# A raw-engine fused transformer block: software-pipelined causal attention over 16 batches, followed by a mixture-of-experts feed-forward over 64 token tiles

A Trainium2 kernel in raw Bass, reviewed for correctness before it was run.

## The reference

~~~python
import numpy as np
import jax
import jax.numpy as jnp
def _softmax(x, axis=-1):
    return jax.nn.softmax(x, axis=axis)
def _gelu(x):
    return jax.nn.gelu(x, approximate=True)
def _silu(x):
    return jax.nn.silu(x)
def _sigmoid(x):
    return jax.nn.sigmoid(x)
def _layernorm(x, axis=-1, eps=1e-05):
    m = jnp.mean(x, axis=axis, keepdims=True)
    v = jnp.var(x, axis=axis, keepdims=True)
    return (x - m) / jnp.sqrt(v + eps)
def _scatter_add(tgt, idx, src, axis=0):
    return tgt.at[idx].add(src)
def _segment_sum(src, seg, n):
    return jax.ops.segment_sum(src, seg, n)
kernel_name = 'mk_sandwich_d1_jaxref_r8_130b8c'
def setup_inputs(seed: int=0):
    np.random.seed(seed)
    _w = jnp.asarray
    def _L0_attn_setup():
        import jax, jax.numpy as jnp
        import numpy as np
        import math
        B, T, C, NH = (4, 256, 128, 16)
        HS = C // NH
        def rope_cache(dim, max_pos):
            half = dim // 2
            inv_freq = 1.0 / 10000.0 ** (jnp.arange(half, dtype=jnp.float32) * 2.0 / dim)
            ang = jnp.arange(max_pos, dtype=jnp.float32)[:, None] * inv_freq[None, :]
            return (jnp.cos(ang), jnp.sin(ang))
        def apply_rope(x, cos, sin):
            x0 = x[..., 0::2]
            x1 = x[..., 1::2]
            c = cos[None, None, :, :]
            s = sin[None, None, :, :]
            r0 = x0 * c - x1 * s
            r1 = x0 * s + x1 * c
            return jnp.stack([r0, r1], axis=-1).reshape(x.shape)
        key = jax.random.key(seed)
        ks = jax.random.split(key, 5)
        sc = 1.0 / math.sqrt(C)
        return {'x': jax.random.normal(ks[0], (B, T, C), jnp.float32), 'Wq': jax.random.normal(ks[1], (C, C), jnp.float32) * sc, 'bq': jnp.zeros((C,), jnp.float32), 'Wk': jax.random.normal(ks[2], (C, C), jnp.float32) * sc, 'bk': jnp.zeros((C,), jnp.float32), 'Wv': jax.random.normal(ks[3], (C, C), jnp.float32) * sc, 'bv': jnp.zeros((C,), jnp.float32), 'Wp': jax.random.normal(ks[4], (C, C), jnp.float32) * sc, 'bp': jnp.zeros((C,), jnp.float32)}
    _L0_attn_in = _L0_attn_setup()
    def _L0_ffn_setup():
        import jax, jax.numpy as jnp
        import numpy as np
        DIM = 128
        INTER = 176
        N_EXPERTS = 16
        TOPK = 2
        N_SHARED = 2
        SHARED_INTER = N_SHARED * INTER
        ROUTE_SCALE = 1.0
        key = jax.random.key(seed)
        ks = jax.random.split(key, 16)
        s = 0.02
        return {'x': jax.random.normal(ks[0], (2, 256, DIM), dtype=jnp.float32), 'gate_w': jax.random.normal(ks[1], (DIM, N_EXPERTS), dtype=jnp.float32) * s, 'gate_b': jnp.zeros((N_EXPERTS,), dtype=jnp.float32), 'w1': jax.random.normal(ks[2], (N_EXPERTS, DIM, INTER), dtype=jnp.float32) * s, 'b1': jnp.zeros((N_EXPERTS, INTER), dtype=jnp.float32), 'w3': jax.random.normal(ks[3], (N_EXPERTS, DIM, INTER), dtype=jnp.float32) * s, 'b3': jnp.zeros((N_EXPERTS, INTER), dtype=jnp.float32), 'w2': jax.random.normal(ks[4], (N_EXPERTS, INTER, DIM), dtype=jnp.float32) * s, 'b2': jnp.zeros((N_EXPERTS, DIM), dtype=jnp.float32), 'sw1': jax.random.normal(ks[5], (DIM, SHARED_INTER), dtype=jnp.float32) * s, 'sb1': jax.random.normal(ks[6], (SHARED_INTER,), dtype=jnp.float32) * s, 'sw3': jax.random.normal(ks[7], (DIM, SHARED_INTER), dtype=jnp.float32) * s, 'sb3': jax.random.normal(ks[8], (SHARED_INTER,), dtype=jnp.float32) * s, 'sw2': jax.random.normal(ks[9], (SHARED_INTER, DIM), dtype=jnp.float32) * s, 'sb2': jax.random.normal(ks[10], (DIM,), dtype=jnp.float32) * s}
    _L0_ffn_in = _L0_ffn_setup()
    _d = {'L0_attn_x': _L0_attn_in['x'], 'L0_attn_Wq': _L0_attn_in['Wq'], 'L0_attn_bq': _L0_attn_in['bq'], 'L0_attn_Wk': _L0_attn_in['Wk'], 'L0_attn_bk': _L0_attn_in['bk'], 'L0_attn_Wv': _L0_attn_in['Wv'], 'L0_attn_bv': _L0_attn_in['bv'], 'L0_attn_Wp': _L0_attn_in['Wp'], 'L0_attn_bp': _L0_attn_in['bp'], 'L0_ffn_gate_w': _L0_ffn_in['gate_w'], 'L0_ffn_gate_b': _L0_ffn_in['gate_b'], 'L0_ffn_w1': _L0_ffn_in['w1'], 'L0_ffn_b1': _L0_ffn_in['b1'], 'L0_ffn_w3': _L0_ffn_in['w3'], 'L0_ffn_b3': _L0_ffn_in['b3'], 'L0_ffn_w2': _L0_ffn_in['w2'], 'L0_ffn_b2': _L0_ffn_in['b2'], 'L0_ffn_sw1': _L0_ffn_in['sw1'], 'L0_ffn_sb1': _L0_ffn_in['sb1'], 'L0_ffn_sw3': _L0_ffn_in['sw3'], 'L0_ffn_sb3': _L0_ffn_in['sb3'], 'L0_ffn_sw2': _L0_ffn_in['sw2'], 'L0_ffn_sb2': _L0_ffn_in['sb2']}
    _x0 = _d['L0_attn_x']
    _d['L0_attn_x'] = jax.random.normal(jax.random.fold_in(jax.random.key(seed), 1), (16, 512, 128), dtype=_x0.dtype)
    del _x0
    return _d
def reference(L0_attn_x, L0_attn_Wq, L0_attn_bq, L0_attn_Wk, L0_attn_bk, L0_attn_Wv, L0_attn_bv, L0_attn_Wp, L0_attn_bp, L0_ffn_gate_w, L0_ffn_gate_b, L0_ffn_w1, L0_ffn_b1, L0_ffn_w3, L0_ffn_b3, L0_ffn_w2, L0_ffn_b2, L0_ffn_sw1, L0_ffn_sb1, L0_ffn_sw3, L0_ffn_sb3, L0_ffn_sw2, L0_ffn_sb2):
    def _L0_attn_ref(x, Wq, bq, Wk, bk, Wv, bv, Wp, bp):
        import jax, jax.numpy as jnp
        import numpy as np
        import math
        B, T, C, NH = (4, 256, 128, 16)
        HS = C // NH
        def rope_cache(dim, max_pos):
            half = dim // 2
            inv_freq = 1.0 / 10000.0 ** (jnp.arange(half, dtype=jnp.float32) * 2.0 / dim)
            ang = jnp.arange(max_pos, dtype=jnp.float32)[:, None] * inv_freq[None, :]
            return (jnp.cos(ang), jnp.sin(ang))
        def apply_rope(x, cos, sin):
            x0 = x[..., 0::2]
            x1 = x[..., 1::2]
            c = cos[None, None, :, :]
            s = sin[None, None, :, :]
            r0 = x0 * c - x1 * s
            r1 = x0 * s + x1 * c
            return jnp.stack([r0, r1], axis=-1).reshape(x.shape)
        Bx, Tx, Cx = x.shape
        def split_heads(y):
            return y.reshape(Bx, Tx, NH, HS).transpose(0, 2, 1, 3)
        q = split_heads(x @ Wq + bq)
        k = split_heads(x @ Wk + bk)
        v = split_heads(x @ Wv + bv)
        cos, sin = rope_cache(HS, Tx)
        q = apply_rope(q, cos, sin)
        k = apply_rope(k, cos, sin)
        att = jnp.einsum('bhqd,bhkd->bhqk', q, k) * (1.0 / math.sqrt(HS))
        causal = jnp.tril(jnp.ones((Tx, Tx), bool))
        att = jnp.where(causal[None, None, :, :], att, jnp.float32(-10000000000.0))
        att = jax.nn.softmax(att, axis=-1)
        y = jnp.einsum('bhqk,bhkd->bhqd', att, v)
        y = y.transpose(0, 2, 1, 3).reshape(Bx, Tx, Cx)
        return y @ Wp + bp
    def _L0_ffn_ref(x, gate_w, gate_b, w1, b1, w3, b3, w2, b2, sw1, sb1, sw3, sb3, sw2, sb2):
        import jax, jax.numpy as jnp
        import numpy as np
        DIM = 128
        INTER = 176
        N_EXPERTS = 16
        TOPK = 2
        N_SHARED = 2
        SHARED_INTER = N_SHARED * INTER
        ROUTE_SCALE = 1.0
        shape = x.shape
        xf = x.reshape(-1, DIM)
        logits = xf @ gate_w + gate_b
        scores = jax.nn.softmax(logits.astype(jnp.float32), axis=-1)
        top_vals, top_idx = jax.lax.top_k(scores, TOPK)
        weights = (top_vals * ROUTE_SCALE).astype(x.dtype)
        cw = (jax.nn.one_hot(top_idx, N_EXPERTS, dtype=x.dtype) * weights[..., None]).sum(axis=1)
        h = jnp.einsum('td,edh->teh', xf, w1) + b1
        g = jnp.einsum('td,edh->teh', xf, w3) + b3
        a = jax.nn.silu(h) * g
        y = jnp.einsum('teh,ehd,te->td', a, w2, cw) + cw @ b2
        z = jax.nn.silu(xf @ sw1 + sb1) * (xf @ sw3 + sb3) @ sw2 + sb2
        return (y + z).reshape(shape)
    x = L0_attn_x
    x = x + _layernorm(_L0_attn_ref(_layernorm(x, axis=-1), L0_attn_Wq, L0_attn_bq, L0_attn_Wk, L0_attn_bk, L0_attn_Wv, L0_attn_bv, L0_attn_Wp, L0_attn_bp), axis=-1)
    x = x + _layernorm(_L0_ffn_ref(_layernorm(x, axis=-1), L0_ffn_gate_w, L0_ffn_gate_b, L0_ffn_w1, L0_ffn_b1, L0_ffn_w3, L0_ffn_b3, L0_ffn_w2, L0_ffn_b2, L0_ffn_sw1, L0_ffn_sb1, L0_ffn_sw3, L0_ffn_sb3, L0_ffn_sw2, L0_ffn_sb2), axis=-1)
    return x
_drawn_inputs = setup_inputs
def setup_inputs(seed=0):
    import zlib
    import numpy as np
    out = dict(_drawn_inputs(seed))
    spreads = {'L0_attn_bq': (0.0, 0.1),
     'L0_attn_bk': (0.0, 0.1),
     'L0_attn_bv': (0.0, 0.1),
     'L0_attn_bp': (0.0, 0.1),
     'L0_ffn_gate_b': (0.0, 0.1),
     'L0_ffn_b1': (0.0, 0.8),
     'L0_ffn_b3': (0.0, 0.8),
     'L0_ffn_b2': (0.0, 0.1)}
    factors = {'L0_ffn_w1': 2.796, 'L0_ffn_w3': 2.785, 'L0_ffn_sb1': 3.108, 'L0_ffn_sb3': 3.002}
    for name, (base, spread) in spreads.items():
        noise = np.random.default_rng([zlib.crc32(name.encode()), seed]).standard_normal(out[name].shape)
        drawn = base * np.exp(spread * noise) if base else spread * noise
        out[name] = jnp.asarray(drawn.astype(out[name].dtype))
    for name, factor in factors.items():
        out[name] = (out[name] * factor).astype(out[name].dtype)
    return out
~~~

## The kernel

A first version; none has passed the check yet.

The kernel computes the whole layer in one program with explicit semaphores. Each attention iteration overlaps three batches: layer norm, QKV and rotary for batch i+2, row maxima for batch i+1, and exponentials with value products for batch i. Queries, keys and negated maxima are split into three bf16 parts, so bf16 matmuls give near-fp32 scores and the maximum is subtracted inside the matmul. The feed-forward phase then streams 128-token tiles through 16 routed and two shared expert slices, building SiLU from tanh and the inverse deviation from a GpSimd power.

~~~python
from contextlib import ExitStack
import numpy as np
import concourse.bass as bass
from concourse import mybir
F32 = mybir.dt.float32
BF16 = mybir.dt.bfloat16
U32 = mybir.dt.uint32
ALU = mybir.AluOpType
ACT = mybir.ActivationFunctionType
AX = mybir.AxisListType
P = 128
NT = 4
NH, HS = 16, 8
HG = 4
NG = NH // HG
NPART = 3
ROWS = NPART * NPART * HS
SROWS = ROWS + NPART
NEG = -1e30
EPS = 1e-5
def free_ap(ap, dims, offset=0):
    return bass.AP(ap.tensor, ap.offset + offset, [list(ap.ap[0])] + [list(d) for d in dims])
class Steps:
    def __init__(self, sem, per):
        self.sem, self.per, self.k, self.base = sem, per, 0, 0
    def round(self, n):
        self.base, self.k = n * self.per, 0
    def did(self, instruction):
        self.k += 1
        instruction.then_inc(self.sem, 1)
    def value(self):
        return self.base + self.k
    def closed(self):
        assert self.k == self.per, (self.k, self.per)
def wait(eng, sem, value):
    if isinstance(value, int) and value <= 0:
        return
    eng.wait_ge(sem, value)
P1_UNITS = [(3, (0, 1)), (3, (2, 3)), (2, (0, 1)), (2, (2, 3)), (1, (0, 1, 2, 3)), (0, (0, 1, 2, 3))]
P2_UNITS = ([(0, (h,)) for h in range(HG)] + [(1, (h,)) for h in range(HG)]
            + [(2, (0, 1)), (2, (2, 3))] + [(3, (0, 1, 2, 3))])
END_UNITS = ["y_transposed", "projected", "x_transposed", "qkv_0", "qkv_1", "qk_transposed"]
P1_N = len(P1_UNITS) * NG
P2_N = len(P2_UNITS)
LN_STEPS = 2 * NT
Z_STEPS = 1 + LN_STEPS + NT - 1
def program(nc, x, Wq, bq, Wk, bk, Wv, bv, Wp, bp, gate_w, gate_b, w1, b1, w3, b3, w2, b2,
            sw1, sb1, sw3, sb3, sw2, sb2, cos, sin, out):
    B, T, C = x.shape
    E, _, INTER = w1.shape
    HALF = INTER // 2
    NE = E + sw1.shape[1] // INTER
    NTILES = B * NT
    assert T == NT * P and C == P and B % 2 == 0
    SCALE = 1.0 / float(np.sqrt(HS))
    ctx = ExitStack()
    with ctx:
        def sb(name, shape, dt=F32):
            return ctx.enter_context(nc.sbuf_tensor(name, shape, dt))
        def sem(name):
            return ctx.enter_context(nc.semaphore(name))
        x1 = nc.dram_tensor("x1_scratch", [B, T, C], F32, kind="Internal").ap()
        wide = [ctx.enter_context(nc.psum_tensor(f"wide{n}", [P, 2, 512], F32)) for n in range(2)]
        score = [ctx.enter_context(nc.psum_tensor(f"score{n}", [P, 512], F32)) for n in range(2)]
        heads_ps = ctx.enter_context(nc.psum_tensor("heads_ps", [P, 512], F32))
        misc = ctx.enter_context(nc.psum_tensor("misc", [P, 512], F32))
        ident = sb("ident", [P, P])
        identb = sb("identb", [P, P], BF16)
        maskneg = sb("maskneg", [P, P], BF16)
        cos_sb = sb("cos_sb", [P, NT, HS])
        sin_sb = sb("sin_sb", [P, NT, HS])
        wqkv = sb("wqkv", [P, 3 * P])
        wp = sb("wp", [P, P])
        bqkv_bc = sb("bqkv_bc", [P, 3 * P])
        bp_bc = sb("bp_bc", [P, P])
        xt = sb("xt", [P, NT, P])
        xr = sb("xr", [P, NT, P])
        st = sb("st", [P, NT, 6])
        mv = sb("mv", [P, NT, 2])
        rstd = sb("rstd", [P, NT])
        vareps = sb("vareps", [P, NT])
        mhalf = sb("mhalf", [P, NT])
        st2 = sb("st2", [P, NT, 6])
        mv2 = sb("mv2", [P, NT, 2])
        rstd2 = sb("rstd2", [P, NT])
        xn = sb("xn", [P, NT, P])
        xnT = sb("xnT", [P, NT * P])
        qk = sb("qk", [P, NT, 2 * P])
        ra = sb("ra", [P, NT, 2 * P])
        rb = sb("rb", [P, NT, 2 * P])
        rot = sb("rot", [P, NT, 2, P])
        rest = sb("rest", [P, 2, T])
        parts = sb("parts", [P, 2, NPART, T], BF16)
        qk4 = sb("qk4", [P, 4, NH, T], BF16)
        q4 = [qk4[0:96, n, :, :] for n in range(2)]
        k4 = [qk4[0:96, 2 + n, :, :] for n in range(2)]
        vext = [sb(f"vext{n}", [P, NT, NH, 32]) for n in range(2)]
        mx = sb("mx", [P, NH, NT])
        mrest = sb("mrest", [64, P])
        mparts = sb("mparts", [64, NPART, P], BF16)
        prob = [sb(f"prob{k}", [P, HG, T - k * P]) for k in range(NT)]
        oT = sb("oT", [P, T])
        rinv = sb("rinv", [P, NT, HG])
        y = sb("y", [P, NT, P])
        yT = sb("yT", [P, T])
        z = sb("z", [P, NT, P])
        weights_in = sem("weights_in")
        ident0 = sem("ident0")
        ident_ready = sem("ident_ready")
        filled = sem("filled")
        x_in = sem("x_in")
        xn_step = sem("xn_step")
        xn_ready = sem("xn_ready")
        x_vareps = sem("x_vareps")
        x_rstd = sem("x_rstd")
        z_vareps = sem("z_vareps")
        z_rstd = sem("z_rstd")
        f_var = sem("f_var")
        f_vareps = sem("f_vareps")
        f_rstd = sem("f_rstd")
        x_transposed = sem("x_transposed")
        xnT_ready = sem("xnT_ready")
        qkv_done = sem("qkv_done")
        v_ready = sem("v_ready")
        qk_biased = sem("qk_biased")
        rope_cos = sem("rope_cos")
        rope_sin = sem("rope_sin")
        rotated = sem("rotated")
        qk_transposed = sem("qk_transposed")
        part1_ready = sem("part1_ready")
        rest_ready = sem("rest_ready")
        part2_ready = sem("part2_ready")
        part3_ready = sem("part3_ready")
        shuffled = sem("shuffled")
        p1_scores = sem("p1_scores")
        p1_max = sem("p1_max")
        max_transposed = sem("max_transposed")
        m_step = sem("m_step")
        m_ready = sem("m_ready")
        m_in = sem("m_in")
        p2_scores = sem("p2_scores")
        exp_done = sem("exp_done")
        masked = sem("masked")
        pv_done = sem("pv_done")
        heads_copied = sem("heads_copied")
        heads_transposed = sem("heads_transposed")
        rinv_ready = sem("rinv_ready")
        y_ready = sem("y_ready")
        y_transposed = sem("y_transposed")
        yT_ready = sem("yT_ready")
        projected = sem("projected")
        xr_in = sem("xr_in")
        z_step = sem("z_step")
        z_ready = sem("z_ready")
        x1_ready = sem("x1_ready")
        x1_out = sem("x1_out")
        N_SHUFFLE = 2 * NPART * NPART * 16
        N_W = 9 * 16
        x_v = x.rearrange("b (t p) c -> b p t c", p=P)
        x1_v = x1.rearrange("b (t p) c -> b p t c", p=P)
        out_v = out.rearrange("b (t p) c -> b p t c", p=P)
        row = lambda a: a.rearrange("(o n) -> o n", o=1)
        def iterations(eng, body):
            body(-2, True, False, False)
            body(-1, True, True, False)
            body(0, True, True, True)
            body(1, True, True, True)
            with eng.Fori(1, B // 2 - 1) as pair:
                body(2 * pair, True, True, True, 0)
                body(2 * pair + 1, True, True, True, 1)
            body(B - 2, False, True, True)
            body(B - 1, False, False, True)
        def par(i, parity):
            return i % 2 if parity is None else parity
        block = ctx.enter_context(nc.Block())
        w13_sb = sb("w13_sb", [P, NE, 2 * INTER])
        w2_sb = sb("w2_sb", [HALF, NE, 2, P])
        b13_bc = free_ap(qk4[:].rearrange("p a h t -> p (a h t)").bitcast(F32), [[2 * INTER, NE], [1, 2 * INTER]])
        gw_sb = sb("gw_sb", [P, E])
        gb_bc = sb("gb_bc", [P, E])
        b2_sb = sb("b2_sb", [E, P])
        sb2_bc = sb("sb2_bc", [P, P])
        iota_e = sb("iota_e", [P, E])
        f_x = sb("f_x", [P, P])
        f_st = sb("f_st", [P, 6])
        f_mv = sb("f_mv", [P, 2])
        f_rs = sb("f_rs", [P, 1])
        f_xn = sb("f_xn", [P, P])
        f_xT = sb("f_xT", [P, P])
        lg = sb("lg", [P, E])
        nmx = sb("nmx", [P, 1])
        ex = sb("ex", [P, E])
        sume = sb("sume", [P, 1])
        rsum = sb("rsum", [P, 1])
        sc = sb("sc", [P, E])
        top = sb("top", [P, 8])
        topi = sb("topi", [P, 8], U32)
        topf = sb("topf", [P, 8])
        oh1 = sb("oh1", [P, E])
        cw = sb("cw", [P, E])
        cwT = sb("cwT", [E, P])
        cwh = sb("cwh", [P, NE])
        hb = [sb(f"hb{n}", [P, 2 * INTER]) for n in range(2)]
        th = [sb(f"th{n}", [P, INTER]) for n in range(2)]
        hs = [sb(f"hs{n}", [P, INTER]) for n in range(2)]
        aa = [sb(f"aa{n}", [P, INTER]) for n in range(2)]
        aT = [sb(f"aT{n}", [HALF, 2, P]) for n in range(2)]
        fz = sb("fz", [P, P])
        fo = [sb(f"fo{n}", [P, P]) for n in range(2)]
        f_fw = sem("f_fw")
        f_in = sem("f_in")
        f_step = sem("f_step")
        f_xn_ready = sem("f_xn_ready")
        f_tr = sem("f_tr")
        f_xT_ready = sem("f_xT_ready")
        f_logits = sem("f_logits")
        f_nmx = sem("f_nmx")
        f_exp = sem("f_exp")
        f_cw = sem("f_cw")
        f_cwtr = sem("f_cwtr")
        f_cwT = sem("f_cwT")
        f_hg = sem("f_hg")
        f_hb = sem("f_hb")
        f_th = sem("f_th")
        f_hs = sem("f_hs")
        f_a = sem("f_a")
        f_atr = sem("f_atr")
        f_aT = sem("f_aT")
        f_y = sem("f_y")
        f_z = sem("f_z")
        f_o = sem("f_o")
        f_out = sem("f_out")
        N_FW = 16 * 16
        @block.sync
        def _(sp):
            for w, s in ((wqkv[:, 0:P], Wq), (wqkv[:, P:2 * P], Wk), (wqkv[:, 2 * P:], Wv), (wp[:], Wp)):
                sp.dma_start(w, s).then_inc(weights_in, 16)
            for n, v in enumerate((bq, bk, bv)):
                sp.dma_start(bqkv_bc[:, n * P:(n + 1) * P], row(v).to_broadcast([P, P])).then_inc(weights_in, 16)
            sp.dma_start(bp_bc[:], row(bp).to_broadcast([P, P])).then_inc(weights_in, 16)
            sp.dma_start(cos_sb[:], cos).then_inc(weights_in, 16)
            sp.dma_start(sin_sb[:], sin).then_inc(weights_in, 16)
            def body(i, a1, p1, p2, parity=None):
                e = par(i, parity)
                if p2:
                    wait(sp, x1_ready, i)
                    sp.dma_start(xr[:], x_v[i]).then_inc(xr_in, 16)
                if a1:
                    wait(sp, xn_ready, i + 2)
                    sp.dma_start(xt[:], x_v[i + 2]).then_inc(x_in, 16)
                if p1:
                    sp.wait_ge(m_ready, i + 2)
                    for r in range(NPART):
                        sp.dma_start(q4[1 - e][ROWS + r:ROWS + r + 1, :, :], mparts[:, r, :]).then_inc(m_in, 16)
                if a1:
                    wait(sp, p2_scores, (i + 1) * P2_N * NG)
                    if isinstance(i, int) and i < 0:
                        sp.wait_ge(filled, 4)
                    sp.wait_ge(part1_ready, i + 3)
                    sp.wait_ge(part3_ready, i + 3)
                    for a in range(NPART):
                        for b in range(NPART):
                            r = (a * NPART + b) * HS
                            sp.dma_start(q4[e][r:r + HS, :, :], parts[:, 0, a, :]).then_inc(shuffled, 16)
                            sp.dma_start(k4[e][r:r + HS, :, :], parts[:, 1, b, :]).then_inc(shuffled, 16)
                if p2:
                    sp.wait_ge(x1_ready, i + 1)
                    sp.dma_start(x1_v[i], z[:]).then_inc(x1_out, 16)
            iterations(sp, body)
            sp.wait_ge(x1_out, B * 16)
            x1_t = x1.rearrange("b (t p) c -> (b t) p c", p=P)
            out_t = out.rearrange("b (t p) c -> (b t) p c", p=P)
            def tile(t, e):
                wait(sp, f_o, t)
                sp.dma_start(f_x[:], x1_t[t]).then_inc(f_in, 16)
                sp.wait_ge(f_o, t + 1)
                sp.dma_start(out_t[t], fo[e][:]).then_inc(f_out, 16)
            tile(0, 0)
            tile(1, 1)
            with sp.Fori(1, NTILES // 2) as pair:
                tile(2 * pair, 0)
                tile(2 * pair + 1, 1)
            sp.wait_ge(f_out, NTILES * 16)
        @block.gpsimd
        def _(pool):
            for m, s in ((ident, 0.0), (identb, 0.0), (maskneg, 0.0)):
                nc.gpsimd.memset(m[:], s).then_inc(ident0, 1)
            nc.gpsimd.memset(mhalf[:], -0.5).then_inc(ident0, 1)
            pool.wait_ge(ident0, 4)
            nc.gpsimd.affine_select(out=ident[:], in_=ident[:], compare_op=ALU.not_equal, fill=1.0, base=0,
                                    pattern=[[-1, P]], channel_multiplier=1).then_inc(ident_ready, 1)
            nc.gpsimd.affine_select(out=identb[:], in_=identb[:], compare_op=ALU.not_equal, fill=1.0, base=0,
                                    pattern=[[-1, P]], channel_multiplier=1).then_inc(ident_ready, 1)
            nc.gpsimd.affine_select(out=maskneg[:], in_=maskneg[:], compare_op=ALU.is_ge, fill=NEG, base=0,
                                    pattern=[[-1, P]], channel_multiplier=1).then_inc(ident_ready, 1)
            nc.gpsimd.iota(iota_e[:], pattern=[[1, E]], base=0, channel_multiplier=0,
                           allow_small_or_imprecise_dtypes=True).then_inc(ident_ready, 1)
            def inverse_deviation(out_, var, added, before, done):
                nc.gpsimd.tensor_scalar(vareps[:, 0:out_.shape[1]], var, EPS, None, ALU.add).then_inc(added, 1)
                pool.wait_ge(added, before + 1)
                nc.gpsimd.tensor_tensor(out_, vareps[:, 0:out_.shape[1]], mhalf[:, 0:out_.shape[1]],
                                        ALU.pow).then_inc(done, 1)
            def body(i, a1, p1, p2, parity=None):
                if p2:
                    for g in range(NG):
                        for kb in range(NT):
                            n = P2_N * g + (4, 8, 10, 11)[kb]
                            pool.wait_ge(exp_done, i * P2_N * NG + n)
                            nc.gpsimd.affine_select(
                                out=prob[kb][:, :, 0:P], in_=prob[kb][:, :, 0:P], compare_op=ALU.is_ge, fill=0.0,
                                base=0, pattern=[[0, HG], [1, P]], channel_multiplier=-1).then_inc(masked, 1)
                if a1:
                    pool.wait_ge(xn_step, (i + 3) * LN_STEPS)
                    inverse_deviation(rstd[:], mv[:].rearrange("p t s -> p (t s)")[:, 1:2 * NT:2], x_vareps, i + 2, x_rstd)
                if p2:
                    if a1:
                        pool.wait_ge(x_rstd, i + 3)
                    else:
                        wait(pool, z_rstd, i)
                    pool.wait_ge(z_step, i * Z_STEPS + 1 + LN_STEPS)
                    inverse_deviation(rstd2[:], mv2[:].rearrange("p t s -> p (t s)")[:, 1:2 * NT:2], z_vareps, i, z_rstd)
                if a1:
                    for t in range(NT):
                        if t % 2 == 0:
                            pool.wait_ge(qk_biased, 2 * (i + 2) + t // 2 + 1)
                            if t == 0:
                                wait(pool, rotated, i + 2)
                        nc.gpsimd.tensor_tensor(
                            free_ap(rb[:, t, :], [[HS, 2 * NH], [2, HS // 2], [1, 2]]),
                            free_ap(qk[:, t, :], [[HS, 2 * NH], [2, HS // 2], [-1, 2]], 1),
                            free_ap(sin_sb[:, t, :], [[0, 2 * NH], [2, HS // 2], [1, 2]]),
                            ALU.mult).then_inc(rope_sin, 1)
                    pool.wait_ge(rest_ready, i + 3)
                    if not (isinstance(i, int) and i < -1):
                        pool.wait_ge(shuffled, (i + 2) * N_SHUFFLE)
                    nc.gpsimd.tensor_copy(parts[:, :, 1, :], rest[:]).then_inc(part2_ready, 1)
                    pool.wait_ge(part2_ready, i + 3)
                    nc.gpsimd.tensor_tensor(parts[:, :, 2, :], rest[:], parts[:, :, 1, :],
                                            ALU.subtract).then_inc(part3_ready, 1)
            pool.wait_ge(weights_in, 160)
            iterations(pool, body)
            def tile(t, e):
                for k in range(2):
                    pool.wait_ge(f_var, 2 * t + k + 1)
                    inverse_deviation(f_rs[:], f_mv[:, 1:2], f_vareps, 2 * t + k, f_rstd)
            pool.wait_ge(z_rstd, B)
            tile(0, 0)
            tile(1, 1)
            with pool.Fori(1, NTILES // 2) as pair:
                tile(2 * pair, 0)
                tile(2 * pair + 1, 1)
        @block.scalar
        def _(act):
            act.dma_start(w13_sb[:, 0:E, 0:INTER], w1.rearrange("e d h -> d e h")).then_inc(f_fw, 16)
            act.dma_start(w13_sb[:, 0:E, INTER:], w3.rearrange("e d h -> d e h")).then_inc(f_fw, 16)
            act.dma_start(w13_sb[:, E:, 0:INTER], sw1.rearrange("d (s h) -> d s h", h=INTER)).then_inc(f_fw, 16)
            act.dma_start(w13_sb[:, E:, INTER:], sw3.rearrange("d (s h) -> d s h", h=INTER)).then_inc(f_fw, 16)
            for k in range(2):
                act.dma_start(w2_sb[:, 0:E, k, :], w2[:, k * HALF:(k + 1) * HALF, :].rearrange("e h d -> h e d")).then_inc(f_fw, 16)
            for s in range(NE - E):
                act.dma_start(w2_sb[:, E + s, :, :], sw2[s * INTER:(s + 1) * INTER, :].rearrange("(k h) d -> h k d", k=2)).then_inc(f_fw, 16)
            act.dma_start(gw_sb[:], gate_w).then_inc(f_fw, 16)
            act.dma_start(gb_bc[:], row(gate_b).to_broadcast([P, E])).then_inc(f_fw, 16)
            act.dma_start(b2_sb[:], b2).then_inc(f_fw, 16)
            act.dma_start(sb2_bc[:], row(sb2).to_broadcast([P, P])).then_inc(f_fw, 16)
            def body(i, a1, p1, p2, parity=None):
                if p2:
                    for g in range(NG):
                        for u, (kb, hs_) in enumerate(P2_UNITS):
                            n = g * P2_N + u
                            N = T - kb * P
                            act.wait_ge(p2_scores, i * P2_N * NG + n + 1)
                            wait(act, pv_done, i * NG * NT + (g - 1) * NT + kb + 1)
                            nc.scalar.activation(free_ap(prob[kb][:, hs_[0], :], [[1, N * len(hs_)]]),
                                                 score[n % 2][:, 0:N * len(hs_)],
                                                 ACT.Exp, scale=SCALE).then_inc(exp_done, 1)
                        act.wait_ge(pv_done, (i * NG + g + 1) * NT)
                        wait(act, heads_transposed, i * NG + g)
                        nc.scalar.activation(oT[:], heads_ps[:], ACT.Copy).then_inc(heads_copied, 1)
                    act.wait_ge(y_transposed, i + 1)
                    nc.scalar.activation(yT[:], wide[0][:, 0, :], ACT.Copy).then_inc(yT_ready, 1)
                if a1:
                    act.wait_ge(x_transposed, i + 3)
                    nc.scalar.activation(xnT[:], wide[0][:, 0, :], ACT.Copy).then_inc(xnT_ready, 1)
                    act.wait_ge(qk_transposed, i + 3)
                    if not (isinstance(i, int) and i < -1):
                        act.wait_ge(shuffled, (i + 2) * N_SHUFFLE)
                    nc.scalar.activation(parts[:, :, 0, :], wide[1][:], ACT.Copy).then_inc(part1_ready, 1)
            iterations(act, body)
            act.wait_ge(p2_scores, B * P2_N * NG)
            for a, bb, lo in ((b1, sb1, 0), (b3, sb3, INTER)):
                act.dma_start(b13_bc[:, 0:E, lo:lo + INTER], bass.AP(a.tensor, a.offset, [[0, P], [INTER, E], [1, INTER]])).then_inc(f_fw, 16)
                act.dma_start(b13_bc[:, E:, lo:lo + INTER], bass.AP(bb.tensor, bb.offset, [[0, P], [INTER, NE - E], [1, INTER]])).then_inc(f_fw, 16)
            def tile(t, e):
                act.wait_ge(f_tr, t + 1)
                nc.scalar.activation(f_xT[:], misc[:, 0:P], ACT.Copy).then_inc(f_xT_ready, 1)
                act.wait_ge(f_nmx, t + 1)
                nc.scalar.activation(ex[:], lg[:], ACT.Exp, bias=nmx[:, 0:1], accum_out=sume[:, 0:1]).then_inc(f_exp, 1)
                act.wait_ge(f_cwtr, t + 1)
                nc.scalar.activation(cwT[:], misc[0:E, 256:256 + P], ACT.Copy).then_inc(f_cwT, 1)
                def down(ei):
                    act.wait_ge(f_atr, t * NE + ei + 1)
                    nc.scalar.activation(aT[ei % 2][:], score[ei % 2][0:HALF, 0:2 * P].rearrange("p (a b) -> p a b", a=2), ACT.Copy).then_inc(f_aT, 1)
                for ei in range(NE):
                    act.wait_ge(f_hb, t * NE + ei + 1)
                    nc.scalar.activation(th[ei % 2][:], hb[ei % 2][:, 0:INTER], ACT.Tanh, scale=0.5).then_inc(f_th, 1)
                    if ei >= 1:
                        down(ei - 1)
                down(NE - 1)
            tile(0, 0)
            tile(1, 1)
            with act.Fori(1, NTILES // 2) as pair:
                tile(2 * pair, 0)
                tile(2 * pair + 1, 1)
        @block.vector
        def _(dve):
            for n in range(2):
                nc.vector.memset(k4[n][64:96, :, :], 1.0).then_inc(filled, 1)
                nc.vector.memset(vext[n][:], 0.0).then_inc(filled, 1)
            dve.wait_ge(filled, 4)
            for n in range(2):
                nc.vector.memset(vext[n][:, :, :, HS:HS + 1], 1.0).then_inc(filled, 1)
            dve.wait_ge(filled, 6)
            dve.wait_ge(weights_in, 160)
            ln1 = Steps(xn_step, LN_STEPS)
            ms = Steps(m_step, 3)
            zs = Steps(z_step, Z_STEPS)
            def maxima(i, g, n, e):
                j, hs_ = P1_UNITS[n]
                u = g * len(P1_UNITS) + n
                dve.wait_ge(p1_scores, (i + 1) * P1_N + u + 1)
                if u == 0:
                    wait(dve, max_transposed, i + 1)
                L = (j + 1) * P
                src = wide[u % 2][:, :, 0:L] if j >= 2 else free_ap(wide[u % 2][:, 0, :], [[L, HG], [1, L]])
                h0 = g * HG + hs_[0]
                nc.vector.tensor_reduce(mx[:, h0:h0 + len(hs_), j:j + 1], src, axis=AX.X,
                                        op=ALU.max).then_inc(p1_max, 1)
            def normalised_heads(i, g):
                dve.wait_ge(heads_transposed, i * NG + g + 1)
                hv = misc[:].rearrange("p (t h d) -> p t h d", t=NT, h=HG)
                if g == 0:
                    wait(dve, y_transposed, i)
                nc.vector.reciprocal(rinv[:].rearrange("p t (h o) -> p t h o", o=1), hv[:, :, :, HS:HS + 1]).then_inc(rinv_ready, 1)
                dve.wait_ge(rinv_ready, i * NG + g + 1)
                nc.vector.tensor_tensor(free_ap(y[:, 0, :], [[P, NT], [HS, HG], [1, HS]], g * HG * HS),
                                        hv[:, :, :, 0:HS],
                                        free_ap(rinv[:, 0, :], [[HG, NT], [1, HG], [0, HS]]),
                                        ALU.mult).then_inc(y_ready, 1)
            def layer_norm(steps, src, st_, mv_, rstd_, dst, rstd_ready, last):
                for t in range(NT):
                    steps.did(nc.vector.bn_stats(st_[:, t, :], src[:, t, :]))
                dve.wait_ge(steps.sem, steps.value())
                for t in range(NT):
                    steps.did(nc.vector.bn_aggr(mv_[:, t, :], st_[:, t, :]))
                dve.wait_ge(*rstd_ready)
                for t in range(NT):
                    ins = nc.vector.tensor_scalar(dst[:, t, :], src[:, t, :], mv_[:, t, 0:1], rstd_[:, t:t + 1],
                                                  ALU.subtract, ALU.mult)
                    last(t, ins)
            def body(i, a1, p1, p2, parity=None):
                e = par(i, parity)
                for g in range(NG):
                    if p1:
                        for n in range(3):
                            maxima(i, g, n, e)
                    if p2 and g >= 1:
                        normalised_heads(i, g - 1)
                    if p1:
                        for n in range(3, 6):
                            maxima(i, g, n, e)
                if p2:
                    normalised_heads(i, NG - 1)
                if a1:
                    ln1.round(i + 2)
                    dve.wait_ge(x_in, 16 * (i + 3))
                    wait(dve, x_transposed, i + 2)
                    layer_norm(ln1, xt, st, mv, rstd, xn, (x_rstd, i + 3),
                               lambda t, ins: ins.then_inc(xn_ready, 1) if t == NT - 1 else None)
                    ln1.closed()
                if p1:
                    ms.round(i + 1)
                    dve.wait_ge(max_transposed, i + 2)
                    wait(dve, m_in, 16 * NPART * (i + 1))
                    mt = misc[0:64, 0:P]
                    ms.did(nc.vector.tensor_scalar(mparts[:, 0, :], mt, -1.0, None, ALU.mult))
                    dve.wait_ge(m_step, ms.value())
                    ms.did(nc.vector.scalar_tensor_tensor(out=mrest[:], in0=mt, scalar=-1.0, in1=mparts[:, 0, :],
                                                          op0=ALU.mult, op1=ALU.subtract))
                    dve.wait_ge(m_step, ms.value())
                    ms.did(nc.vector.tensor_copy(mparts[:, 1, :], mrest[:]))
                    dve.wait_ge(m_step, ms.value())
                    nc.vector.tensor_tensor(mparts[:, 2, :], mrest[:], mparts[:, 1, :], ALU.subtract).then_inc(m_ready, 1)
                    ms.closed()
                if p2:
                    zs.round(i)
                    dve.wait_ge(projected, i + 1)
                    wait(dve, x1_out, 16 * i)
                    zs.did(nc.vector.tensor_tensor(z[:], wide[1][:, 0, :].rearrange("p (t c) -> p t c", t=NT),
                                                   free_ap(bp_bc[:], [[0, NT], [1, P]]), ALU.add))
                    dve.wait_ge(z_step, zs.value())
                    layer_norm(zs, z, st2, mv2, rstd2, z, (z_rstd, i + 1),
                               lambda t, ins: zs.did(ins) if t < NT - 1 else ins.then_inc(z_ready, 1))
                    zs.closed()
                    dve.wait_ge(z_ready, i + 1)
                    dve.wait_ge(xr_in, 16 * (i + 1))
                    nc.vector.tensor_tensor(z[:], z[:], xr[:], ALU.add).then_inc(x1_ready, 1)
                if a1:
                    if not (isinstance(i, int) and i < 0):
                        dve.wait_ge(pv_done, (i + 1) * NG * NT)
                    ve = vext[e]
                    for u in range(2):
                        dve.wait_ge(qkv_done, 2 * (i + 2) + u + 1)
                        if u == 0:
                            wait(dve, rope_sin, NT * (i + 2))
                        nc.vector.tensor_tensor(
                            ve[:, 2 * u:2 * u + 2, :, 0:HS],
                            wide[1 - u][:, :, 2 * P:3 * P].rearrange("p t (h d) -> p t h d", h=NH),
                            free_ap(bqkv_bc[:], [[0, 2], [HS, NH], [1, HS]], 2 * P), ALU.add).then_inc(v_ready, 1)
                        nc.vector.tensor_tensor(qk[:, 2 * u:2 * u + 2, :], wide[1 - u][:, :, 0:2 * P],
                                                free_ap(bqkv_bc[:], [[0, 2], [1, 2 * P]]), ALU.add).then_inc(qk_biased, 1)
                    dve.wait_ge(qk_biased, 2 * (i + 3))
                    nc.vector.tensor_tensor(free_ap(ra[:, 0, :], [[2 * P, NT], [HS, 2 * NH], [1, HS]]),
                                            free_ap(qk[:, 0, :], [[2 * P, NT], [HS, 2 * NH], [1, HS]]),
                                            free_ap(cos_sb[:, 0, :], [[HS, NT], [0, 2 * NH], [1, HS]]),
                                            ALU.mult).then_inc(rope_cos, 1)
                    dve.wait_ge(rope_cos, i + 3)
                    dve.wait_ge(rope_sin, NT * (i + 3))
                    wait(dve, qk_transposed, i + 2)
                    heads_first = [[P, 2 * NT], [HS, NH], [1, HS]]
                    nc.vector.tensor_tensor(free_ap(rot[:, 0, 0, :], [[P, 2 * NT], [1, NH], [NH, HS]]),
                                            free_ap(ra[:, 0, :], heads_first), free_ap(rb[:, 0, :], heads_first),
                                            ALU.add).then_inc(rotated, 1)
                    dve.wait_ge(part1_ready, i + 3)
                    wait(dve, part3_ready, i + 2)
                    nc.vector.tensor_tensor(rest[:], wide[1][:], parts[:, :, 0, :], ALU.subtract).then_inc(rest_ready, 1)
            iterations(dve, body)
            dve.wait_ge(f_fw, N_FW)
            dve.wait_ge(ident_ready, 4)
            nc.vector.memset(cwh[:], 0.5).then_inc(filled, 1)
            dve.wait_ge(filled, 7)
            fs = Steps(f_step, 13)
            def tile(t, e):
                fs.round(t)
                def link(ins):
                    fs.did(ins)
                    dve.wait_ge(f_step, fs.value())
                dve.wait_ge(f_in, 16 * (t + 1))
                link(nc.vector.bn_stats(f_st[:], f_x[:]))
                nc.vector.bn_aggr(f_mv[:], f_st[:]).then_inc(f_var, 1)
                dve.wait_ge(f_rstd, 2 * t + 1)
                nc.vector.tensor_scalar(f_xn[:], f_x[:], f_mv[:, 0:1], f_rs[:, 0:1], ALU.subtract, ALU.mult).then_inc(f_xn_ready, 1)
                dve.wait_ge(f_logits, t + 1)
                link(nc.vector.tensor_tensor(lg[:], heads_ps[:, 0:E], gb_bc[:], ALU.add))
                nc.vector.reduce_max(nmx[:], lg[:], AX.X, negate=True).then_inc(f_nmx, 1)
                dve.wait_ge(f_exp, t + 1)
                link(nc.vector.reciprocal(rsum[:], sume[:]))
                link(nc.vector.tensor_scalar(sc[:], ex[:], rsum[:, 0:1], None, ALU.mult))
                link(nc.vector.max(top[:], sc[:]))
                link(nc.vector.max_index(topi[:], top[:], sc[:]))
                link(nc.vector.tensor_copy(topf[:], topi[:]))
                link(nc.vector.tensor_scalar(oh1[:], iota_e[:], topf[:, 0:1], top[:, 0:1], ALU.is_equal, ALU.mult))
                link(nc.vector.tensor_scalar(cw[:], iota_e[:], topf[:, 1:2], top[:, 1:2], ALU.is_equal, ALU.mult))
                link(nc.vector.tensor_tensor(cw[:], cw[:], oh1[:], ALU.add))
                link(nc.vector.tensor_scalar(cwh[:, 0:E], cw[:], 0.5, None, ALU.mult))
                nc.vector.tensor_copy(lg[:], cw[:]).then_inc(f_cw, 1)
                for ei in range(NE):
                    b = ei % 2
                    n = t * NE + ei
                    dve.wait_ge(f_hg, n + 1)
                    wait(dve, f_a, n - 1)
                    nc.vector.tensor_tensor(hb[b][:], wide[b][:, 0, 0:2 * INTER], b13_bc[:, ei, :], ALU.add).then_inc(f_hb, 1)
                    if ei >= 1:
                        gated(t, ei - 1)
                gated(t, NE - 1)
                dve.wait_ge(f_y, t + 1)
                link(nc.vector.tensor_tensor(fz[:], heads_ps[:, 128:256], sb2_bc[:], ALU.add))
                link(nc.vector.bn_stats(f_st[:], fz[:]))
                nc.vector.bn_aggr(f_mv[:], f_st[:]).then_inc(f_var, 1)
                dve.wait_ge(f_rstd, 2 * t + 2)
                nc.vector.tensor_scalar(fz[:], fz[:], f_mv[:, 0:1], f_rs[:, 0:1], ALU.subtract, ALU.mult).then_inc(f_z, 1)
                dve.wait_ge(f_z, t + 1)
                wait(dve, f_out, 16 * (t - 1))
                nc.vector.tensor_tensor(fo[e][:], fz[:], f_x[:], ALU.add).then_inc(f_o, 1)
                fs.closed()
            def gated(t, ei):
                b = ei % 2
                n = t * NE + ei
                dve.wait_ge(f_th, n + 1)
                nc.vector.scalar_tensor_tensor(out=hs[b][:], in0=th[b][:], scalar=1.0, in1=hb[b][:, 0:INTER],
                                               op0=ALU.add, op1=ALU.mult).then_inc(f_hs, 1)
                dve.wait_ge(f_hs, n + 1)
                wait(dve, f_atr, n - 1)
                nc.vector.scalar_tensor_tensor(out=aa[b][:], in0=hs[b][:], scalar=cwh[:, ei:ei + 1], in1=hb[b][:, INTER:],
                                               op0=ALU.mult, op1=ALU.mult).then_inc(f_a, 1)
            tile(0, 0)
            tile(1, 1)
            with dve.Fori(1, NTILES // 2) as pair:
                tile(2 * pair, 0)
                tile(2 * pair + 1, 1)
        @block.tensor
        def _(pe):
            pe.wait_ge(weights_in, 160)
            pe.wait_ge(ident_ready, 4)
            pe.wait_ge(filled, 6)
            def p1_unit(i, g, n, e):
                j, hs_ = P1_UNITS[n]
                u = g * len(P1_UNITS) + n
                if u >= 2:
                    pe.wait_ge(p1_max, (i + 1) * P1_N + u - 1)
                elif u == 0:
                    pass
                L = (j + 1) * P
                for k, h4 in enumerate(hs_):
                    h = g * HG + h4
                    if j >= 2:
                        o = wide[u % 2][:, k, 0:L]
                    else:
                        at = k * L
                        o = wide[u % 2][:, at // 512, at % 512:at % 512 + L]
                    nc.tensor.matmul(o, q4[1 - e][0:ROWS, h, j * P:(j + 1) * P], k4[1 - e][0:ROWS, h, 0:L],
                                     start=True, stop=False)
                    last = nc.tensor.matmul(o[:, j * P:L], identb[:], maskneg[:], start=False, stop=True)
                last.then_inc(p1_scores, 1)
            def p2_unit(i, g, n, e):
                kb, hs_ = P2_UNITS[n]
                u = g * P2_N + n
                N = T - kb * P
                wait(pe, exp_done, i * P2_N * NG + u - 1)
                for k, h4 in enumerate(hs_):
                    h = g * HG + h4
                    last = nc.tensor.matmul(score[u % 2][:, k * N:(k + 1) * N],
                                            k4[e][0:SROWS, h, kb * P:(kb + 1) * P], q4[e][0:SROWS, h, kb * P:T],
                                            start=True, stop=True)
                last.then_inc(p2_scores, 1)
            def values(i, g, kb, e):
                pe.wait_ge(masked, (i * NG + g) * NT + kb + 1)
                if kb == 0:
                    wait(pe, heads_copied, i * NG + g)
                for h4 in range(HG):
                    last = nc.tensor.matmul(heads_ps[32 * h4:32 * h4 + 32, kb * P:T],
                                            vext[e][:, kb, g * HG + h4, :], prob[kb][:, h4, :],
                                            start=(kb == 0), stop=(kb == NT - 1))
                last.then_inc(pv_done, 1)
            def heads_back(i, g):
                pe.wait_ge(heads_copied, i * NG + g + 1)
                wait(pe, y_ready, i * NG + g)
                if g == 0:
                    wait(pe, m_ready, i + 1)
                for t in range(NT):
                    last = nc.tensor.transpose(misc[:, t * P:(t + 1) * P], oT[:, t * P:(t + 1) * P], ident[:])
                last.then_inc(heads_transposed, 1)
            def body(i, a1, p1, p2, parity=None):
                e = par(i, parity)
                if p2:
                    pe.wait_ge(m_in, 16 * NPART * (i + 1))
                    pe.wait_ge(v_ready, 2 * (i + 1))
                for g in range(NG):
                    if p1 and g == 0:
                        pe.wait_ge(shuffled, (i + 2) * N_SHUFFLE)
                        wait(pe, rest_ready, i + 2)
                    todo = []
                    if p2:
                        s = [("s", n) for n in range(P2_N)]
                        todo = s[0:4] + ["1"] + s[4:6] + ["1"] + s[6:8] + [("v", 0), "b", "1"] + s[8:10] + [("v", 1), "1"] + s[10:11] + [("v", 2), "1", "1", ("v", 3)]
                    else:
                        todo = ["1"] * 6
                    n1 = 0
                    for what in todo:
                        if what == "1":
                            if p1:
                                p1_unit(i, g, n1, e)
                            n1 += 1
                        elif what == "b":
                            if g >= 1:
                                heads_back(i, g - 1)
                        elif what[0] == "s":
                            p2_unit(i, g, what[1], e)
                        else:
                            values(i, g, what[1], e)
                if p2:
                    heads_back(i, NG - 1)
                if p1:
                    pe.wait_ge(p1_max, (i + 2) * P1_N)
                    if p2:
                        pe.wait_ge(y_ready, (i + 1) * NG)
                    nc.tensor.transpose(misc[0:64, 0:P], mx[:].rearrange("p h t -> p (h t)"), ident[:]).then_inc(max_transposed, 1)
                if p2:
                    pe.wait_ge(y_ready, (i + 1) * NG)
                    for t in range(NT):
                        last = nc.tensor.transpose(wide[0][:, 0, t * P:(t + 1) * P], y[:, t, :], ident[:])
                    last.then_inc(y_transposed, 1)
                    pe.wait_ge(yT_ready, i + 1)
                    for t in range(NT):
                        last = nc.tensor.matmul(wide[1][:, 0, t * P:(t + 1) * P], yT[:, t * P:(t + 1) * P], wp[:],
                                                start=True, stop=True)
                    last.then_inc(projected, 1)
                if a1:
                    pe.wait_ge(xn_ready, i + 3)
                    for t in range(NT):
                        last = nc.tensor.transpose(wide[0][:, 0, t * P:(t + 1) * P], xn[:, t, :], ident[:])
                    last.then_inc(x_transposed, 1)
                    pe.wait_ge(xnT_ready, i + 3)
                    if p2:
                        pe.wait_ge(z_step, Z_STEPS * i + 1)
                    for u in range(2):
                        if u == 1:
                            pass
                        for t in range(2):
                            tt = 2 * u + t
                            last = nc.tensor.matmul(wide[1 - u][:, t, 0:3 * P], xnT[:, tt * P:(tt + 1) * P], wqkv[:],
                                                    start=True, stop=True)
                        last.then_inc(qkv_done, 1)
                    pe.wait_ge(rotated, i + 3)
                    for s in range(2):
                        for t in range(NT):
                            last = nc.tensor.transpose(wide[1][:, s, t * P:(t + 1) * P], rot[:, t, s, :], ident[:])
                    last.then_inc(qk_transposed, 1)
            iterations(pe, body)
            pe.wait_ge(f_fw, N_FW)
            pe.wait_ge(x1_ready, B)
            def tile(t, e):
                pe.wait_ge(f_xn_ready, t + 1)
                wait(pe, f_cwT, t)
                nc.tensor.transpose(misc[:, 0:P], f_xn[:], ident[:]).then_inc(f_tr, 1)
                pe.wait_ge(f_xT_ready, t + 1)
                nc.tensor.matmul(heads_ps[:, 0:E], f_xT[:], gw_sb[:], start=True, stop=True).then_inc(f_logits, 1)
                def up(ei):
                    n = t * NE + ei
                    wait(pe, f_hb, n - 1)
                    nc.tensor.matmul(wide[ei % 2][:, 0, 0:2 * INTER], f_xT[:], w13_sb[:, ei, :], start=True, stop=True).then_inc(f_hg, 1)
                def across(ei):
                    n = t * NE + ei
                    pe.wait_ge(f_a, n + 1)
                    wait(pe, f_aT, n - 1)
                    for k in range(2):
                        last = nc.tensor.transpose(score[ei % 2][0:HALF, k * P:(k + 1) * P], aa[ei % 2][:, k * HALF:(k + 1) * HALF], ident[:])
                    last.then_inc(f_atr, 1)
                def down(ei):
                    n = t * NE + ei
                    pe.wait_ge(f_aT, n + 1)
                    for k in range(2):
                        last = nc.tensor.matmul(heads_ps[:, 128:256], aT[ei % 2][:, k, :], w2_sb[:, ei, k, :],
                                                start=(ei == 0 and k == 0), stop=False)
                up(0)
                up(1)
                pe.wait_ge(f_cw, t + 1)
                nc.tensor.transpose(misc[0:E, 256:256 + P], lg[:], ident[:]).then_inc(f_cwtr, 1)
                for ei in range(2, NE + 2):
                    if ei < NE:
                        up(ei)
                    across(ei - 2)
                    if ei >= 3:
                        down(ei - 3)
                down(NE - 1)
                pe.wait_ge(f_cwT, t + 1)
                nc.tensor.matmul(heads_ps[:, 128:256], cwT[:], b2_sb[:], start=False, stop=True).then_inc(f_y, 1)
            tile(0, 0)
            tile(1, 1)
            with pe.Fori(1, NTILES // 2) as pair:
                tile(2 * pair, 0)
                tile(2 * pair + 1, 1)
NAMES = ["attn_x", "attn_Wq", "attn_bq", "attn_Wk", "attn_bk", "attn_Wv", "attn_bv", "attn_Wp", "attn_bp",
         "ffn_gate_w", "ffn_gate_b", "ffn_w1", "ffn_b1", "ffn_w3", "ffn_b3", "ffn_w2", "ffn_b2",
         "ffn_sw1", "ffn_sb1", "ffn_sw3", "ffn_sb3", "ffn_sw2", "ffn_sb2"]
def rope_tables(length, dim):
    inv = (np.float32(1.0) / np.float32(10000.0) ** (np.arange(dim // 2, dtype=np.float32) * np.float32(2.0) / np.float32(dim))).astype(np.float32)
    ang = np.arange(length, dtype=np.float32)[:, None] * inv[None, :]
    c = np.repeat(np.cos(ang), 2, axis=1)
    s = np.repeat(np.sin(ang), 2, axis=1) * np.tile(np.array([-1.0, 1.0], np.float32), dim // 2)
    lay = lambda a: np.ascontiguousarray(a.astype(np.float32).reshape(length // P, P, dim).transpose(1, 0, 2))
    return lay(c), lay(s)
def kernel(**inputs):
    import concourse.bacc as bacc
    from concourse.bass_utils import run_bass_kernel_spmd
    nc = bacc.Bacc("TRN2", target_bir_lowering=False, num_devices=1)
    arrays, args = {}, []
    for name in NAMES:
        arrays[name] = np.ascontiguousarray(inputs["L0_" + name])
    arrays["cos"], arrays["sin"] = rope_tables(arrays["attn_x"].shape[1], HS)
    for name, a in arrays.items():
        args.append(nc.dram_tensor(name, a.shape, mybir.dt.from_np(a.dtype), kind="ExternalInput").ap())
    out = nc.dram_tensor("out", arrays["attn_x"].shape, F32, kind="ExternalOutput").ap()
    program(nc, *args, out)
    r = run_bass_kernel_spmd(nc, [arrays], core_ids=[0])
    return r.results[0]["out"]
~~~

## The check

The check is the build for the chip, then a run in the instruction-level simulator with its race detector on. The run must end, and the outputs must be finite and agree with the reference within bounds. The ways it can end:

A. it passes
B. a data race: two accesses to the same memory (SBUF, PSUM or DRAM) that nothing orders, a PSUM bank conflict among them
C. a semaphore race: a wait that different increments can meet, or an increment or clear that is not ordered with a wait and can change what the wait sees
D. deadlock or hang: instructions wait on each other for ever, whether the build finds the cycle, the simulator stops, or the run times out
E. NaN or inf turns up in an output or on the way
F. wrong values: finite, but they differ from the reference by more than the check allows
G. a read of memory that was never written or still holds another tile's data, or an access out of bounds
H. the build refuses the kernel: no space, an operand or instruction that the hardware rules do not allow, or a check of the builder such as low-precision accumulation
I. the chip stops the program with an error

## The review, before the run

**Space.** The SBUF tensors sum to about 210.9 kB per partition against roughly 213 kB usable. The fit is tight and depends on `b13_bc` aliasing `qk4`. Its late loads follow `act.wait_ge(p2_scores, B * P2_N * NG)`. By then PE has also waited for every `shuffled` and `m_in` transfer, so nothing still uses `qk4`. PSUM is exactly eight banks: 4 in `wide`, 2 in `score`, then `heads_ps` and `misc`.

**Counts.**
- `weights_in` gets 10 DMAs, which is 160.
- `f_fw` gets 12 early and 4 late DMAs, which is 256 = `N_FW`.
- `shuffled` gets 18 DMAs, which is 288 per batch.
- `Z_STEPS` is 1+8+3 = 12, and `fs` has 13 `link` calls.
- P1 has 24 units and P2 has 44 per batch. Both are even, so `u % 2` keeps its parity across batches.

**`wide`.** The empty branch `elif u == 0: pass` looks like a lost wait. `wait(pe, rest_ready, i + 2)` stands before the first P1 unit. `rest` follows the bias adds on VectorE and the ACT copy through `part1_ready`, so both tensors are free. The empty `u == 1` branch in QKV is covered by `xnT_ready` and the full `p1_max` wait. In batch 15, `projected` overwrites `wide[1]` without a direct wait on batch 14's `z`. `y_ready` of batch 15 comes later on VectorE and orders it.

**`misc`, `heads_ps`, `score`.** `heads_back` waits on `y_ready`, and for g = 0 on `m_ready, i + 1`. Value matmuls wait on `heads_copied`. Score unit u waits on exponential u-2. In the feed-forward phase, `down(0)` follows the logits read through `f_a` and `f_aT`. The accumulation group in columns 128:256 therefore meets no other `start` in its bank. Each head's `start` in `values` clears only its own quadrant, as the Trainium skill's PSUM page describes.

**`qk4`.** The shuffle for batch i+2 reuses batch i's parity after `p2_scores, (i + 1) * P2_N * NG`. Rows 72..74 of K hold 1.0, ordered by `filled`. Rows 75..95 are never read.

**SBUF reuse.**
- `vareps` has three users; each rewrite is ordered by `x_rstd`, `z_rstd` or VectorE's own wait on them or on `f_rstd`.
- `parts` is guarded by `shuffled`, `rest` by `part3_ready`, and `vext` by `pv_done`.
- `prob` is guarded by `pv_done` of the previous group.
- `aT` is safe because `across(n)` follows `down(n-2)` on PE.
- `th`, `hb` and `aa` are each two deep, with matching waits.

**Deadlock.** The PE order (v0, heads back, third P1 unit) matches VectorE's order (three maxima, heads, three maxima). The later stages run in compatible order on every engine.

**Layout and numerics.** `rot` puts channel d*16+h on the partition, which agrees with the flat order of the shuffle destination. The transposed maxima are ordered h*4+j, which flattens to h*512+t. The rotary sign and pair swap are right. `(tanh(h/2)+1)*h` times `0.5*cw` times the gate gives the weighted SiLU product. Unmasked exponentials stay modest and are zeroed by `affine_select`.

**Least trusted place.** `f_out` serves both `fo` buffers. Store t-1 is issued after `f_o` reaches t, which by the `f_out` count alone guarantees stores only through t-3. By count alone, `wait(dve, f_out, 16 * (t - 1))` can therefore run with stores t-2 and t-1 both outstanding. By count alone, for t = 3, the threshold 32 could come from store 0 plus a mixture of stores 1 and 2. The Trainium skill's DMA page asks for one semaphore per in-flight slot for this reason. Both stores come from one issuing queue, and a tile of 18 experts lasts much longer than a 64 KiB store. If the detector counts one queue's completions as ordered, the wait stands; otherwise it is a semaphore race. Every other DMA semaphore has one round in flight when it is waited on.

Smaller doubts are DMAs whose two sides differ in shape but not in element count, the negative step in the rotary read, and `pow` on GpSimd.

Chances: A 0.48, B 0.05, C 0.29, D 0.03, E 0.01, F 0.04, G 0.02, H 0.07, I 0.01

Forecast: A

## The result

The version passed the check.

## Why

The run ended and the simulator reported no race, so the waits held in that run. It gives no margins and times no single wait. The orderings below are read from the code, and the slips named are not run.

**`wide` between the QKV stage and the next maxima.** The first P1 unit has no `p1_max` wait (`elif u == 0: pass`). Its guard is `wait(pe, rest_ready, i + 2)`, placed before the unit. `rest` is the last VectorE instruction of the earlier iteration. It comes after both bias adds and after `part1_ready`, so all reads of `wide[0]` and `wide[1]` are finished. The line before it, `pe.wait_ge(shuffled, (i + 2) * N_SHUFFLE)`, already implies the same: the shuffles follow `part3_ready`, which GpSimd raises after `rest_ready`. With neither wait, the P1 matmuls could write banks that VectorE and ScalarE still read.

**Accumulation bits in shared banks.** In P1 units with `j < 2`, two or four heads share a bank. Each head runs its `start=True` matmul and its mask matmul back to back before the next head starts. Issuing all starts first would clear the earlier heads' bits, and their masks would then overwrite the diagonal scores. In `values`, each head has its own 32 partitions, and `kb == 0` covers all 512 columns. In the feed-forward phase the only other `start` in the bank of `heads_ps` is the logits matmul. PE issues it before the group opens in columns 128:256. VectorE reads the logits before `f_a`, which `down` needs through `f_aT`.

**The mask and the maxima.** P1 has queries on partitions and adds `maskneg`. P2 has keys on partitions and zeroes with `channel_multiplier=-1`. The GpSimd waits use `(4, 8, 10, 11)[kb]`, which match the 4, 4, 2 and 1 units per key block in `P2_UNITS`. An entry too small could let the mask run on `prob[kb]` before all its exponentials were written.

**`prob` reuse.** ScalarE waits for `pv_done, i * NG * NT + (g - 1) * NT + kb + 1`, which is the previous group's product with that same key block. It is a second guard: at the end of each group ScalarE has already waited for all of that group's products, with `act.wait_ge(pv_done, (i * NG + g + 1) * NT)`.

**`qk4` and its alias.** `b13_bc` needs 18 × 352 = 6336 fp32 values per partition, and `qk4` holds 16384. The late loads follow the last P2 score matmul. That matmul in turn follows every shuffle and every maxima transfer.

**Feed-forward double buffers.** `hb`, `aa`, `wide` and `score` each wait for item n-2. `th` has no such wait of its own; `f_hb` of item n, which ScalarE waits for, follows `f_a` of item n-2. `aT` has no wait of its own on its readers. PE issues `down(n-2)` before `across(n)`, and ScalarE writes `aT` only after `f_atr` of item n.

**Parity.** P1 has 24 units and P2 has 44 per batch. Both are even, so `u % 2` continues correctly from batch to batch. An odd P2 count would pair a batch's first unit with the wrong buffer's wait. P1 does not depend on this, since each batch ends with the full `p1_max` wait.

**Not settled.** In tile t, `wait(dve, f_out, 16 * (t - 1))` runs after store t-1 has been issued. By count alone, increments from store t-1 could stand in for missing ones of store t-2. The check accepted this. Nothing shown tells whether the detector treats stores from one queue as ordered. The pass also gives no size for the error against the bound.

## On a chip

The `f_out` wait is the open point: the Trainium skill's page "DMA: Bandwidth & Descriptors" states that completion is not in order per issuing engine, and that two transfers in flight on one semaphore have let a wait pass early on trn2. Here all of tile t-1 and most of tile t, each with 18 expert slices, stand between store t-2 and the reuse of its `fo` buffer, so an early pass looks unlikely, and VectorE's wait on `f_in` for load t, which SP issues behind store t-2 on the same queue, also stands before the reuse. No chip run is shown.

## The review in hindsight

The forecast was right. What decided it was tracing the two empty branches to real guards: `rest_ready` for the first P1 unit, and `xnT_ready` with the full `p1_max` wait for QKV. Both look like deleted waits, and stopping there would have given a data race.

The review also found the one wait that counts do not justify, `f_out`, and split its chances between A and C accordingly. The pass does not show that suspicion to be groundless on a chip. It shows only that the check did not object.

One flaw is real. The review says `f_o` reaching t "guarantees stores only through t-3". By count alone it guarantees less. In tile 2 the wait is for 16 while stores 0 and 1 are both issued, so even store 0 is not proved finished by that count. By count alone, the earliest doubtful trip is therefore t = 2, not the t = 3 the review worked out.

"Unmasked exponentials stay modest" was stated without numbers. The subtracted maximum is taken over causal keys alone, so no code line caps the scores of future keys before they are zeroed; their size rests on the layer norm and on the scale of the weights and biases.

## What to carry to other kernels

When a wait seems to be missing, look for the last reader of the buffer and ask whether some later signal already waited for implies it; an empty branch is not yet a fault. For each DMA semaphore, count how many transfers can be outstanding at the wait: if the awaited value is less than the sum of all of them, the count does not say which has landed; consider one semaphore per buffer, with one transfer in flight on each. Where several accumulation groups share a PSUM bank, check that each group closes before the next `start` that touches any of the same 32-partition quadrants.
